# A change to a kernel

A Trainium2 kernel in raw Bass. Each change is traced through the code before it is run; then its result is given, and at the end why.

## The inputs

From the reference program:

~~~python
kernel_name = 'mk_dlrm_tower_d1_rec_r8_418a2e'
~~~

The reference program's inputs, by name, type and shape:

~~~text
dense_ctx: float32 [2048, 16]
ids: int32 [2048, 32]
tbl_0: float32 [1000, 16]
tbl_1: float32 [125000, 16]
tbl_2: float32 [12500, 16]
tbl_3: float32 [1000, 16]
tbl_4: float32 [1000, 16]
tbl_5: float32 [1250, 16]
tbl_6: float32 [125000, 16]
tbl_7: float32 [125000, 16]
tbl_8: float32 [12500, 16]
tbl_9: float32 [1000, 16]
tbl_10: float32 [125000, 16]
tbl_11: float32 [12500, 16]
tbl_12: float32 [1250, 16]
tbl_13: float32 [12500, 16]
tbl_14: float32 [1250, 16]
tbl_15: float32 [125000, 16]
tbl_16: float32 [1250, 16]
tbl_17: float32 [12500, 16]
tbl_18: float32 [1000, 16]
tbl_19: float32 [1250, 16]
tbl_20: float32 [1000, 16]
tbl_21: float32 [1000, 16]
tbl_22: float32 [12500, 16]
tbl_23: float32 [125000, 16]
tbl_24: float32 [12500, 16]
tbl_25: float32 [12500, 16]
tbl_26: float32 [125000, 16]
tbl_27: float32 [1000, 16]
tbl_28: float32 [12500, 16]
tbl_29: float32 [1250, 16]
tbl_30: float32 [1000, 16]
tbl_31: float32 [1250, 16]
W_top1: float32 [208, 512]
b_top1: float32 [512]
W_top2: float32 [512, 256]
b_top2: float32 [256]
W_top3: float32 [256, 1]
L0_rec_W0: float32 [32, 32, 64]
L0_rec_W1: float32 [32, 64, 64]
L0_rec_W2: float32 [32, 64, 64]
~~~

## The kernel

This version passes the check below.

~~~python
from contextlib import ExitStack
import concourse.bass as bass
from concourse import mybir
import numpy as np
ALU = mybir.AluOpType
ACT = mybir.ActivationFunctionType
AX_X = mybir.AxisListType.X
F32 = mybir.dt.float32
I32 = mybir.dt.int32
P = 128
FIELDS = 32
DIM = 16
K = 64
BATCH = 2048
Q = P // FIELDS
SB = 64
STEPS = BATCH // SB
COLS = SB * DIM
BLK = COLS // 2
XI = COLS // Q // DIM
TILES = BATCH // P
C0 = 5
HALF = FIELDS // 2
CL = FIELDS * K // P
NT = CL // 2
NA = C0
NB = NT - NA
DVE_STEP = 2 * CL
H1, H2 = 512, 256
DENSE = 16
TOP = K + DENSE
GROUPS_L1 = [(0, 3), (3, 2), (5, 3), (8, 3), (11, 2), (13, 2), (15, 1)]
GROUPS_L2 = [(0, 2), (2, 3), (5, 3), (8, 3), (11, 2), (13, 3)]
GATHERED_BEFORE = [48, 56, 75, 94, 112]
MLP1_AFTER, MLP2_AFTER = 9, 13
def gathers_before(s):
    n = GATHERED_BEFORE[s] if s < len(GATHERED_BEFORE) else XI * (s + 3)
    return min(n, XI * STEPS)
def z_before(s):
    return 0 if s == 0 else 3 * s - 2
def build_kernel(nc, ids, table, first_row, dense_t, w0_mh, w0_hm, w1, w2, w_top1, b_top1, w_top2,
                 b_top2, w_top3, scratch, y):
    with ExitStack() as ctx:
        def sb(name, shape, dt=F32):
            return ctx.enter_context(nc.sbuf_tensor(name, shape, dt))
        def psum(name, shape, dt=F32):
            return ctx.enter_context(nc.psum_tensor(name, shape, dt))
        def sem(name):
            return ctx.enter_context(nc.semaphore(name))
        ids_s = sb("ids_s", [P, STEPS * XI], I32)
        first_s = sb("first_s", [P, 1], I32)
        x_rows = sb("x_rows", [P, 2, XI * DIM])
        spread_a = sb("spread_a", [P, 3, NA, COLS])
        spread_b = sb("spread_b", [P, 2, NB, COLS])
        q_tile = sb("q_tile", [P, COLS])
        p_dve = sb("p_dve", [P, CL, COLS])
        p_l0 = sb("p_l0", [P, C0, COLS])
        out_l = sb("out_l", [P, 3, BLK])
        z = sb("z", [P, 2, 3, 2, SB // 2])
        z_all = sb("z_all", [P, 2, P])
        h1 = sb("h1", [P, H1 // P, P])
        h2 = sb("h2", [P, H2 // P, P])
        y_row = sb("y_row", [1, P])
        w0_b = sb("w0_b", [P, C0 - 1, K])
        w0_s = sb("w0_s", [P, C0, K])
        w0_lb = sb("w0_lb", [HALF, K])
        w1_s = sb("w1_s", [P, CL, K])
        w2_s = sb("w2_s", [P, CL, K])
        wt1 = sb("wt1", [P, 2, H1])
        wt2 = sb("wt2", [P, H1 // P, H2])
        wt3 = sb("wt3", [P, H2 // P])
        bt1 = sb("bt1", [P, H1 // P])
        bt2 = sb("bt2", [P, H2 // P])
        acc = [psum(f"acc{n}", [P, BLK]) for n in range(3)]
        mlp_acc = psum("mlp_acc", [P, H1])
        xa = psum("xa", [P, COLS])
        xb = psum("xb", [P, COLS])
        ids_loaded = sem("ids_loaded")
        ids_rest_loaded = sem("ids_rest_loaded")
        w_loaded = sem("w_loaded")
        ids_ready = sem("ids_ready")
        w0_ready = sem("w0_ready")
        gathered = [sem(f"gathered{u}") for u in range(2)]
        x_stored = sem("x_stored")
        q_loaded = sem("q_loaded")
        a_loaded = [sem(f"a_loaded{u}") for u in range(3)]
        b_loaded = [sem(f"b_loaded{u}") for u in range(2)]
        l0_made = sem("l0_made")
        l0_used = sem("l0_used")
        dve_made = sem("dve_made")
        dve_used = sem("dve_used")
        x1a_ready = sem("x1a_ready")
        x1b_ready = sem("x1b_ready")
        x2a_ready = sem("x2a_ready")
        x2b_ready = sem("x2b_ready")
        out_ready = [sem(f"out{n}_ready") for n in range(3)]
        z_made = sem("z_made")
        z_moved = sem("z_moved")
        dense_loaded = sem("dense_loaded")
        mlp_made = sem("mlp_made")
        mlp_done = sem("mlp_done")
        y_stored = sem("y_stored")
        CONSTS = [
            (w0_s[:, 0:C0 - 1, :], w0_mh[0:(C0 - 1) * P].rearrange("(c p) k -> p c k", p=P)),
            (w0_b[:], w0_hm[0:(C0 - 1) * P].rearrange("(c p) k -> p c k", p=P)),
            (w0_s[0:HALF, C0 - 1, :], w0_mh[(C0 - 1) * P:]), (w0_lb[:], w0_hm[(C0 - 1) * P:]),
            (w1_s[:], w1.rearrange("(c p) k -> p c k", p=P)),
            (w2_s[:], w2.rearrange("(c p) k -> p c k", p=P)),
            (wt2[:], w_top2.rearrange("(c p) n -> p c n", p=P)),
            (wt3[:], w_top3), (bt1[:], b_top1), (bt2[:], b_top2),
            (wt1[:, 0, :], w_top1[0:P]), (wt1[0:TOP, 1, :], w_top1[P:]),
        ]
        LOADED = 16 * len(CONSTS)
        FIRST_IDS = 2 * XI
        block = ctx.enter_context(nc.Block())
        @block.sync
        def _(sp):
            def store_x(s):
                sp.wait_ge(gathered[s % 2], 16 * XI * (s // 2 + 1))
                for first in 0, FIELDS:
                    dst = scratch[s, first:first + FIELDS, :].rearrange("m (j n) -> (m j) n", j=Q)
                    sp.dma_start(dst, x_rows[:, s % 2, :]).then_inc(x_stored, 16)
            def load_tiles(s, dst, first_tile, n, signal):
                for q in range(Q):
                    first = scratch[s, Q * first_tile + q:Q * first_tile + q + 1, :]
                    src = bass.AP(first.tensor, first.offset, [[COLS, FIELDS], [Q * COLS, n], [1, COLS]])
                    sp.dma_start(dst[q * FIELDS:(q + 1) * FIELDS], src).then_inc(signal, 16)
            def load_a(s):
                if s >= 3:
                    sp.wait_ge(dve_made, DVE_STEP * (s - 2))
                sp.wait_ge(x_stored, 32 * (s + 1))
                load_tiles(s, spread_a[:, s % 3], 0, NA, a_loaded[s % 3])
            def load_b(s):
                if s >= 2:
                    sp.wait_ge(dve_made, DVE_STEP * (s - 1))
                load_tiles(s, spread_b[:, s % 2], NA, NB, b_loaded[s % 2])
            def load_q(s):
                if s >= 1:
                    sp.wait_ge(l0_made, C0 * s)
                for q in range(Q):
                    sp.dma_start(q_tile[q * FIELDS:(q + 1) * FIELDS, :],
                                 scratch[s, 0:FIELDS, :]).then_inc(q_loaded, 16)
            sp.dma_start(ids_s[:, 0:FIRST_IDS], ids[:, 0:FIRST_IDS]).then_inc(ids_loaded, 16)
            sp.dma_start(first_s[:], first_row).then_inc(ids_loaded, 16)
            sp.dma_start(ids_s[:, FIRST_IDS:], ids[:, FIRST_IDS:]).then_inc(ids_rest_loaded, 16)
            for dst, src in CONSTS:
                sp.dma_start(dst, src).then_inc(w_loaded, 16)
            store_x(0)
            sp.wait_ge(x_stored, 32)
            load_q(0)
            load_a(0)
            load_b(0)
            store_x(1)
            load_a(1)
            load_q(1)
            store_x(2)
            for s in range(STEPS - 1):
                if s + 2 < STEPS:
                    load_a(s + 2)
                load_b(s + 1)
                if s + 2 < STEPS:
                    load_q(s + 2)
                if s + 3 < STEPS:
                    store_x(s + 3)
        @block.gpsimd
        def _(pool):
            def gather(n):
                s, i = divmod(n, XI)
                if n == 0:
                    pool.wait_ge(ids_ready, 1)
                if n == FIRST_IDS:
                    pool.wait_ge(ids_ready, 2)
                if i == 0 and s >= 2:
                    pool.wait_ge(x_stored, 32 * (s - 1))
                nc.gpsimd.indirect_dma_start(
                    out=x_rows[:, s % 2, i * DIM:(i + 1) * DIM], out_offset=None, in_=table,
                    in_offset=bass.IndirectOffsetOnAxis(ap=ids_s[:, n:n + 1], axis=0),
                ).then_inc(gathered[s % 2], 16)
            def first_layer_products(s):
                pool.wait_ge(q_loaded, 16 * Q * (s + 1))
                pool.wait_ge(a_loaded[s % 3], 16 * Q * (s // 3 + 1))
                pool.wait_ge(l0_used, C0 * s)
                for c, n, rows in (0, 2, P), (2, 2, P), (4, 1, HALF):
                    q = q_tile[0:rows, :].rearrange("p (o n) -> p o n", o=1).broadcast_to([rows, n, COLS])
                    nc.gpsimd.tensor_tensor(p_l0[0:rows, c:c + n, :], spread_a[0:rows, s % 3, c:c + n, :],
                                            q, ALU.mult).then_inc(l0_made, n)
            made = 0
            for s in range(STEPS - 1):
                for n in range(made, gathers_before(s)):
                    gather(n)
                made = gathers_before(s)
                first_layer_products(s + 1)
        @block.scalar
        def _(act):
            def relu_a(n, signal):
                for b in range(2):
                    for to in 0, K:
                        last = nc.scalar.activation(xa[to:to + K, b * BLK:(b + 1) * BLK],
                                                    acc[n][b * K:(b + 1) * K, :], ACT.Relu)
                    last.then_inc(signal, 1)
            def relu_b(n, signal):
                for b in range(2):
                    lo, hi = acc[n][b * K:b * K + FIELDS, :], acc[n][b * K + FIELDS:(b + 1) * K, :]
                    for q in range(Q):
                        last = nc.scalar.activation(
                            xb[q * FIELDS:(q + 1) * FIELDS, b * BLK:(b + 1) * BLK],
                            hi if q % 2 == 0 else lo, ACT.Relu)
                    last.then_inc(signal, 1)
            def x1_a(s):
                act.wait_ge(l0_used, C0 * (s + 1))
                if s > 0:
                    act.wait_ge(dve_made, DVE_STEP * (s - 1) + CL + NT)
                relu_a(0, x1a_ready)
            def out_0(s):
                if s > 0:
                    act.wait_ge(z_made, z_before(s))
                nc.scalar.activation(out_l[:, 0, :], acc[0][:], ACT.Relu).then_inc(out_ready[0], 1)
            def x1_b(s):
                if s > 0:
                    act.wait_ge(dve_made, DVE_STEP * s)
                relu_b(0, x1b_ready)
            def x2_a(s):
                act.wait_ge(dve_used, DVE_STEP * s + CL)
                relu_a(1, x2a_ready)
            def x2_b(s):
                relu_b(1, x2b_ready)
            def out_1(s):
                if s > 0:
                    act.wait_ge(z_made, z_before(s) + 2)
                nc.scalar.activation(out_l[:, 1, :], acc[1][:], ACT.Relu).then_inc(out_ready[1], 1)
            def out_2(s):
                act.wait_ge(dve_used, DVE_STEP * (s + 1))
                if s > 0:
                    act.wait_ge(z_made, z_before(s) + 1)
                nc.scalar.activation(out_l[:, 2, :], acc[2][:], ACT.Relu).then_inc(out_ready[2], 1)
            def move_z(t):
                act.wait_ge(z_made, z_before(2 * t + 2) + 2)
                for to, k, n in (0, 0, 0), (K, 0, 1), (0, 1, 2):
                    to_cols = z_all[to:to + K, k, :].rearrange("p (u b i) -> p b u i", u=2, b=2)
                    for b in range(2):
                        last = nc.scalar.activation(to_cols[:, b], z[b * K:(b + 1) * K, t % 2, n],
                                                    ACT.Copy)
                last.then_inc(z_moved, 1)
            def load_dense(t):
                act.dma_start(z_all[K:TOP, 1, :], dense_t[:, t * P:(t + 1) * P]).then_inc(dense_loaded, 16)
            def mlp1(t):
                act.wait_ge(mlp_made, 3 * t + 1)
                for n in range(H1 // P):
                    last = nc.scalar.activation(h1[:, n, :], mlp_acc[:, n * P:(n + 1) * P], ACT.Relu,
                                                bias=bt1[:, n:n + 1])
                last.then_inc(mlp_done, 1)
                if t + 1 < TILES:
                    load_dense(t + 1)
            def mlp2(t):
                act.wait_ge(mlp_made, 3 * t + 2)
                for n in range(H2 // P):
                    last = nc.scalar.activation(h2[:, n, :], mlp_acc[:, n * P:(n + 1) * P], ACT.Relu,
                                                bias=bt2[:, n:n + 1])
                last.then_inc(mlp_done, 1)
            def mlp3(t):
                act.wait_ge(mlp_made, 3 * t + 3)
                if t > 0:
                    act.wait_ge(y_stored, 16 * t)
                nc.scalar.activation(y_row[:], mlp_acc[0:1, 0:P], ACT.Copy).then_inc(mlp_done, 1)
                act.wait_ge(mlp_done, 3 * t + 3)
                act.dma_start(y[:, t * P:(t + 1) * P], y_row[:]).then_inc(y_stored, 16)
            load_dense(0)
            act.wait_ge(w_loaded, LOADED)
            x1_a(0)
            out_0(0)
            for s in range(STEPS):
                t = s // 2 - 1 if s % 2 == 0 and s >= 2 else None
                x1_b(s)
                if s > 0:
                    out_2(s - 1)
                if s % 2 == 1 and s >= 3:
                    mlp3(s // 2 - 1)
                x2_a(s)
                x2_b(s)
                out_1(s)
                if t is not None:
                    move_z(t)
                if s + 1 < STEPS:
                    x1_a(s + 1)
                    out_0(s + 1)
                if t is not None:
                    mlp1(t)
                    mlp2(t)
            out_2(STEPS - 1)
            move_z(TILES - 1)
            mlp1(TILES - 1)
            mlp2(TILES - 1)
            mlp3(TILES - 1)
            act.wait_ge(y_stored, 16 * TILES)
        @block.vector
        def _(dve):
            def over(x, n, rows=P):
                return x.rearrange("p (o n) -> p o n", o=1).broadcast_to([rows, n, x.shape[1]])
            def tiles(s, c, n):
                c = c % NT
                return spread_a[:, s % 3, c:c + n] if c < NA else spread_b[:, s % 2, c - NA:c - NA + n]
            def slots_free(i, n):
                if i + n > CL:
                    dve.wait_ge(dve_used, i + n - CL)
            def products(s, layer_from, c, n):
                i = DVE_STEP * s + layer_from + c
                slots_free(i, n)
                x = xa if c < NT else xb
                nc.vector.tensor_tensor(p_dve[:, c:c + n, :], tiles(s, c, n), over(x[:], n),
                                        ALU.mult).then_inc(dve_made, n)
            def layer1(s):
                for c, n in GROUPS_L1:
                    if c == 0:
                        dve.wait_ge(x1a_ready, 2 * (s + 1))
                        dve.wait_ge(a_loaded[s % 3], 16 * Q * (s // 3 + 1))
                    if c == NA:
                        dve.wait_ge(b_loaded[s % 2], 16 * Q * (s // 2 + 1))
                    if c == NT:
                        dve.wait_ge(x1b_ready, 2 * (s + 1))
                    products(s, 0, c, n)
            def layer2(s):
                (_, n), *others = GROUPS_L2
                slots_free(DVE_STEP * s + CL, n)
                for b in range(2):
                    cols = slice(b * BLK, (b + 1) * BLK)
                    dve.wait_ge(x2a_ready, 2 * s + b + 1)
                    last = nc.vector.tensor_tensor(p_dve[:, 0:n, cols], tiles(s, 0, n)[:, :, cols],
                                                   over(xa[:, cols], n), ALU.mult)
                last.then_inc(dve_made, n)
                for c, n in others:
                    if c == NT:
                        dve.wait_ge(x2b_ready, 2 * (s + 1))
                    products(s, CL, c, n)
            def sums(s, n):
                if n == 0 and s % 2 == 0 and s >= 4:
                    dve.wait_ge(z_moved, s // 2 - 1)
                dve.wait_ge(out_ready[n], s + 1)
                nc.vector.reduce_sum(z[:, s // 2 % 2, n, s % 2, :],
                                     out_l[:, n, :].rearrange("p (i d) -> p i d", d=DIM),
                                     AX_X).then_inc(z_made, 1)
            dve.wait_ge(ids_loaded, 32)
            nc.vector.tensor_tensor(ids_s[:, 0:FIRST_IDS], ids_s[:, 0:FIRST_IDS],
                                    first_s[:].broadcast_to([P, FIRST_IDS]), ALU.add).then_inc(ids_ready, 1)
            dve.wait_ge(ids_rest_loaded, 16)
            nc.vector.tensor_tensor(ids_s[:, FIRST_IDS:], ids_s[:, FIRST_IDS:],
                                    first_s[:].broadcast_to([P, STEPS * XI - FIRST_IDS]),
                                    ALU.add).then_inc(ids_ready, 1)
            dve.wait_ge(w_loaded, LOADED)
            for part in (w0_s[FIELDS:K, 0, :], w0_b[FIELDS:K, 0, :]), (w0_s[K:, 0, :], w0_b[K:, 0, :]), \
                    (w0_s[:, 1:C0 - 1, :], w0_b[:, 1:, :]), (w0_s[0:HALF, C0 - 1, :], w0_lb[:]):
                nc.vector.tensor_tensor(part[0], part[0], part[1], ALU.add).then_inc(w0_ready, 1)
            dve.wait_ge(q_loaded, 16 * Q)
            dve.wait_ge(a_loaded[0], 16 * Q)
            for c, n, rows in (0, 2, P), (2, 2, P), (4, 1, HALF):
                nc.vector.tensor_tensor(p_l0[0:rows, c:c + n, :], spread_a[0:rows, 0, c:c + n, :],
                                        over(q_tile[0:rows, :], n, rows), ALU.mult).then_inc(l0_made, n)
            for s in range(STEPS):
                layer1(s)
                if s > 0:
                    sums(s - 1, 2)
                    sums(s - 1, 1)
                sums(s, 0)
                layer2(s)
            sums(STEPS - 1, 1)
            sums(STEPS - 1, 2)
        @block.tensor
        def _(pe):
            def contract(n, w, prod, start, stop):
                for b in range(2):
                    last = nc.tensor.matmul(acc[n][b * K:(b + 1) * K, :], w,
                                            prod[:, b * BLK:(b + 1) * BLK], start=start, stop=stop)
                return last
            def layer0(s):
                for c in range(C0):
                    rows = P if c < C0 - 1 else HALF
                    if c == 0 and s > 0:
                        pe.wait_ge(x1b_ready, 2 * s)
                        pe.wait_ge(out_ready[0], s)
                    pe.wait_ge(l0_made, C0 * s + c + 1)
                    contract(0, w0_s[0:rows, c, :], p_l0[0:rows, c, :], c == 0, c == C0 - 1
                             ).then_inc(l0_used, 1)
            def chunk(s, layer, c):
                w = w1_s if layer == 1 else w2_s
                if c == 0 and s > 0:
                    pe.wait_ge(out_ready[layer], s)
                pe.wait_ge(dve_made, DVE_STEP * s + CL * (layer - 1) + c + 1)
                contract(layer, w[:, c, :], p_dve[:, c, :], c == 0, c == CL - 1).then_inc(dve_used, 1)
            def mlp1(t):
                pe.wait_ge(z_moved, t + 1)
                pe.wait_ge(dense_loaded, 16 * (t + 1))
                if t > 0:
                    pe.wait_ge(mlp_done, 3 * t)
                for n in range(H1 // P):
                    cols = slice(n * P, (n + 1) * P)
                    nc.tensor.matmul(mlp_acc[:, cols], wt1[:, 0, cols], z_all[:, 0, :],
                                     start=True, stop=False)
                    last = nc.tensor.matmul(mlp_acc[:, cols], wt1[0:TOP, 1, cols], z_all[0:TOP, 1, :],
                                            start=False, stop=True)
                last.then_inc(mlp_made, 1)
            def mlp2(t):
                pe.wait_ge(mlp_done, 3 * t + 1)
                for n in range(H2 // P):
                    cols = slice(n * P, (n + 1) * P)
                    for k in range(H1 // P):
                        last = nc.tensor.matmul(mlp_acc[:, cols], wt2[:, k, cols], h1[:, k, :],
                                                start=(k == 0), stop=(k == H1 // P - 1))
                last.then_inc(mlp_made, 1)
            def mlp3(t):
                pe.wait_ge(mlp_done, 3 * t + 2)
                for k in range(H2 // P):
                    last = nc.tensor.matmul(mlp_acc[0:1, 0:P], wt3[:, k:k + 1], h2[:, k, :],
                                            start=(k == 0), stop=(k == H2 // P - 1))
                last.then_inc(mlp_made, 1)
            pe.wait_ge(w_loaded, LOADED)
            pe.wait_ge(w0_ready, 4)
            layer0(0)
            for s in range(STEPS):
                t = s // 2 - 1 if s % 2 == 0 and s >= 2 else None
                for c in range(CL):
                    chunk(s, 1, c)
                if 0 < s < STEPS - 1:
                    layer0(s + 1)
                for c in range(CL):
                    chunk(s, 2, c)
                    if s == 0 and c == NT:
                        layer0(1)
                    if t is not None and c == MLP1_AFTER:
                        mlp1(t)
                    if t is not None and c == MLP2_AFTER:
                        mlp2(t)
                if t is not None:
                    mlp3(t)
            mlp1(TILES - 1)
            mlp2(TILES - 1)
            mlp3(TILES - 1)
def pairs():
    delta, m = np.divmod(np.arange(FIELDS * HALF), FIELDS)
    delta = np.concatenate([delta, np.full(HALF, HALF)])
    m = np.concatenate([m, np.arange(HALF)])
    return m, (m + delta) % FIELDS
def layer_rows():
    c, p = np.divmod(np.arange(CL * P), P)
    m = (p % FIELDS + Q * (c % NT) + p // FIELDS) % FIELDS
    h = (p + FIELDS * (c // NT)) % K
    return m * K + h
def kernel(**inputs):
    import concourse.bacc as bacc
    from concourse.bass_utils import run_bass_kernel_spmd
    raw = {k: np.asarray(v) for k, v in inputs.items()}
    m, h = pairs()
    w0 = raw["L0_rec_W0"]
    tables = [raw[f"tbl_{f}"] for f in range(FIELDS)]
    starts = np.cumsum([0] + [len(t) for t in tables[:-1]]).astype(np.int32)
    arrays = dict(
        ids=raw["ids"].reshape(STEPS, Q, XI, FIELDS).transpose(3, 1, 0, 2).reshape(P, STEPS * XI),
        table=np.concatenate(tables), first_row=np.repeat(starts, Q)[:, None],
        dense_t=raw["dense_ctx"].T, w0_mh=w0[m, h], w0_hm=w0[h, m],
        w1=raw["L0_rec_W1"].reshape(FIELDS * K, K)[layer_rows()],
        w2=raw["L0_rec_W2"].reshape(FIELDS * K, K)[layer_rows()],
        w_top1=raw["W_top1"], b_top1=raw["b_top1"].reshape(H1 // P, P).T,
        w_top2=raw["W_top2"], b_top2=raw["b_top2"].reshape(H2 // P, P).T,
        w_top3=raw["W_top3"].reshape(H2 // P, P).T,
    )
    arrays = {f"in_{k}": np.ascontiguousarray(v) for k, v in arrays.items()}
    nc = bacc.Bacc("TRN2", target_bir_lowering=False, num_devices=1)
    aps = {k[3:]: nc.dram_tensor(k, v.shape, mybir.dt.from_np(v.dtype), kind="ExternalInput").ap()
           for k, v in arrays.items()}
    y = nc.dram_tensor("y", (1, BATCH), F32, kind="ExternalOutput").ap()
    scratch = nc.dram_tensor("x0_of_steps", (STEPS, 2 * FIELDS, COLS), F32, kind="Internal").ap()
    build_kernel(nc, scratch=scratch, y=y, **aps)
    result = run_bass_kernel_spmd(nc, [arrays], core_ids=[0])
    return result.results[0]["y"].reshape(BATCH, 1)
~~~

## The check

Each version is built for the chip and then run in the instruction-level simulator with its race detector on. The run must end, and the outputs must be finite and agree with the reference within bounds. A version can fail by a data race, a semaphore race, a deadlock, NaN or inf, wrong values, a read of memory that it has not written, or a refusal by the build. The simulator fills memory that was never written with NaN and refuses most reads of bytes that still belong to an earlier tile.

## Change 1, to the kernel above

~~~diff
--- before.py
+++ after.py
@@ -20,22 +20,28 @@
 XI = COLS // Q // DIM
 TILES = BATCH // P
 C0 = 5
-HALF = FIELDS // 2
+CP = C0 - 1
 CL = FIELDS * K // P
 NT = CL // 2
-NA = C0
+NA = CP
 NB = NT - NA
-DVE_STEP = 2 * CL
+POOL_CHUNK = NT - 1
+CD = CL - 1
+DVE_STEP = 2 * CD
 H1, H2 = 512, 256
 DENSE = 16
 TOP = K + DENSE
-GROUPS_L1 = [(0, 3), (3, 2), (5, 3), (8, 3), (11, 2), (13, 2), (15, 1)]
-GROUPS_L2 = [(0, 2), (2, 3), (5, 3), (8, 3), (11, 2), (13, 3)]
-GATHERED_BEFORE = [48, 56, 75, 94, 112]
+GROUPS_L1 = [(0, 4), (4, 3), (8, 2), (10, 2), (12, 1), (13, 1), (14, 1), (15, 1)]
+GROUPS_L2 = [(0, 2), (2, 2), (4, 3), (8, 4), (12, 4)]
+POOL_AFTER_L1, POOL_AFTER_L2 = 9, 11
+GATHERED_BEFORE = [48, 57, 74, 91, 108, 125, 142]
+LATE = 4
 MLP1_AFTER, MLP2_AFTER = 9, 13
 def gathers_before(s):
     n = GATHERED_BEFORE[s] if s < len(GATHERED_BEFORE) else XI * (s + 3)
     return min(n, XI * STEPS)
+def dve_slot(c):
+    return c if c < POOL_CHUNK else c - 1
 def z_before(s):
     return 0 if s == 0 else 3 * s - 2
 def build_kernel(nc, ids, table, first_row, dense_t, w0_mh, w0_hm, w1, w2, w_top1, b_top1, w_top2,
@@ -53,7 +59,9 @@
         spread_a = sb("spread_a", [P, 3, NA, COLS])
         spread_b = sb("spread_b", [P, 2, NB, COLS])
         q_tile = sb("q_tile", [P, COLS])
-        p_dve = sb("p_dve", [P, CL, COLS])
+        p_dve = sb("p_dve", [P, CD, COLS])
+        p_pool = sb("p_pool", [P, COLS])
+        x_s = sb("x_s", [P, COLS])
         p_l0 = sb("p_l0", [P, C0, COLS])
         out_l = sb("out_l", [P, 3, BLK])
         z = sb("z", [P, 2, 3, 2, SB // 2])
@@ -61,9 +69,8 @@
         h1 = sb("h1", [P, H1 // P, P])
         h2 = sb("h2", [P, H2 // P, P])
         y_row = sb("y_row", [1, P])
-        w0_b = sb("w0_b", [P, C0 - 1, K])
+        w0_b = sb("w0_b", [P, CP, K])
         w0_s = sb("w0_s", [P, C0, K])
-        w0_lb = sb("w0_lb", [HALF, K])
         w1_s = sb("w1_s", [P, CL, K])
         w2_s = sb("w2_s", [P, CL, K])
         wt1 = sb("wt1", [P, 2, H1])
@@ -86,9 +93,13 @@
         a_loaded = [sem(f"a_loaded{u}") for u in range(3)]
         b_loaded = [sem(f"b_loaded{u}") for u in range(2)]
         l0_made = sem("l0_made")
+        squares_made = sem("squares_made")
         l0_used = sem("l0_used")
         dve_made = sem("dve_made")
         dve_used = sem("dve_used")
+        pool_made = sem("pool_made")
+        pool_used = sem("pool_used")
+        xs_ready = sem("xs_ready")
         x1a_ready = sem("x1a_ready")
         x1b_ready = sem("x1b_ready")
         x2a_ready = sem("x2a_ready")
@@ -101,9 +112,9 @@
         mlp_done = sem("mlp_done")
         y_stored = sem("y_stored")
         CONSTS = [
-            (w0_s[:, 0:C0 - 1, :], w0_mh[0:(C0 - 1) * P].rearrange("(c p) k -> p c k", p=P)),
-            (w0_b[:], w0_hm[0:(C0 - 1) * P].rearrange("(c p) k -> p c k", p=P)),
-            (w0_s[0:HALF, C0 - 1, :], w0_mh[(C0 - 1) * P:]), (w0_lb[:], w0_hm[(C0 - 1) * P:]),
+            (w0_s[:, 0:CP, :], w0_mh[0:CP * P].rearrange("(c p) k -> p c k", p=P)),
+            (w0_b[:], w0_hm.rearrange("(c p) k -> p c k", p=P)),
+            (w0_s[0:FIELDS, CP, :], w0_mh[CP * P:]),
             (w1_s[:], w1.rearrange("(c p) k -> p c k", p=P)),
             (w2_s[:], w2.rearrange("(c p) k -> p c k", p=P)),
             (wt2[:], w_top2.rearrange("(c p) n -> p c n", p=P)),
@@ -122,7 +133,8 @@
                     sp.dma_start(dst, x_rows[:, s % 2, :]).then_inc(x_stored, 16)
             def load_tiles(s, dst, first_tile, n, signal):
                 for q in range(Q):
-                    first = scratch[s, Q * first_tile + q:Q * first_tile + q + 1, :]
+                    o = Q * first_tile + q + 1
+                    first = scratch[s, o:o + 1, :]
                     src = bass.AP(first.tensor, first.offset, [[COLS, FIELDS], [Q * COLS, n], [1, COLS]])
                     sp.dma_start(dst[q * FIELDS:(q + 1) * FIELDS], src).then_inc(signal, 16)
             def load_a(s):
@@ -136,7 +148,8 @@
                 load_tiles(s, spread_b[:, s % 2], NA, NB, b_loaded[s % 2])
             def load_q(s):
                 if s >= 1:
-                    sp.wait_ge(l0_made, C0 * s)
+                    sp.wait_ge(l0_made, CP * s)
+                    sp.wait_ge(squares_made, s)
                 for q in range(Q):
                     sp.dma_start(q_tile[q * FIELDS:(q + 1) * FIELDS, :],
                                  scratch[s, 0:FIELDS, :]).then_inc(q_loaded, 16)
@@ -180,16 +193,33 @@
                 pool.wait_ge(q_loaded, 16 * Q * (s + 1))
                 pool.wait_ge(a_loaded[s % 3], 16 * Q * (s // 3 + 1))
                 pool.wait_ge(l0_used, C0 * s)
-                for c, n, rows in (0, 2, P), (2, 2, P), (4, 1, HALF):
-                    q = q_tile[0:rows, :].rearrange("p (o n) -> p o n", o=1).broadcast_to([rows, n, COLS])
-                    nc.gpsimd.tensor_tensor(p_l0[0:rows, c:c + n, :], spread_a[0:rows, s % 3, c:c + n, :],
-                                            q, ALU.mult).then_inc(l0_made, n)
-            made = 0
-            for s in range(STEPS - 1):
-                for n in range(made, gathers_before(s)):
+                q = q_tile[:].rearrange("p (o n) -> p o n", o=1).broadcast_to([P, 2, COLS])
+                for c in 0, 2:
+                    nc.gpsimd.tensor_tensor(p_l0[:, c:c + 2, :], spread_a[:, s % 3, c:c + 2, :],
+                                            q, ALU.mult).then_inc(l0_made, 2)
+            def product(s, layer):
+                n = 2 * s + layer - 1
+                pool.wait_ge(xs_ready, n + 1)
+                if layer == 1:
+                    pool.wait_ge(b_loaded[s % 2], 16 * Q * (s // 2 + 1))
+                if n > 0:
+                    pool.wait_ge(pool_used, n)
+                nc.gpsimd.tensor_tensor(p_pool[:], spread_b[:, s % 2, POOL_CHUNK - NA, :], x_s[:],
+                                        ALU.mult).then_inc(pool_made, 1)
+            for n in range(gathers_before(0)):
+                gather(n)
+            product(0, 1)
+            for s in range(STEPS):
+                if s + 1 < STEPS:
+                    first_layer_products(s + 1)
+                late = max(gathers_before(s), gathers_before(s + 1) - LATE)
+                for n in range(gathers_before(s), late):
                     gather(n)
-                made = gathers_before(s)
-                first_layer_products(s + 1)
+                product(s, 2)
+                for n in range(late, gathers_before(s + 1)):
+                    gather(n)
+                if s + 1 < STEPS:
+                    product(s + 1, 1)
         @block.scalar
         def _(act):
             def relu_a(n, signal):
@@ -206,10 +236,25 @@
                             xb[q * FIELDS:(q + 1) * FIELDS, b * BLK:(b + 1) * BLK],
                             hi if q % 2 == 0 else lo, ACT.Relu)
                     last.then_inc(signal, 1)
+            def squares(s):
+                act.wait_ge(q_loaded, 16 * Q * (s + 1))
+                if s > 0:
+                    act.wait_ge(l0_used, C0 * s)
+                nc.scalar.activation(p_l0[0:FIELDS, CP, :], q_tile[0:FIELDS, :],
+                                     ACT.Square).then_inc(squares_made, 1)
+            def x_for_pool(s, layer):
+                n = 2 * s + layer - 1
+                if n > 0:
+                    act.wait_ge(pool_made, n)
+                for b in range(2):
+                    for to in 0, K:
+                        last = nc.scalar.activation(x_s[to:to + K, b * BLK:(b + 1) * BLK],
+                                                    acc[layer - 1][b * K:(b + 1) * K, :], ACT.Relu)
+                last.then_inc(xs_ready, 1)
             def x1_a(s):
                 act.wait_ge(l0_used, C0 * (s + 1))
                 if s > 0:
-                    act.wait_ge(dve_made, DVE_STEP * (s - 1) + CL + NT)
+                    act.wait_ge(dve_made, DVE_STEP * (s - 1) + CD + POOL_CHUNK)
                 relu_a(0, x1a_ready)
             def out_0(s):
                 if s > 0:
@@ -220,7 +265,7 @@
                     act.wait_ge(dve_made, DVE_STEP * s)
                 relu_b(0, x1b_ready)
             def x2_a(s):
-                act.wait_ge(dve_used, DVE_STEP * s + CL)
+                act.wait_ge(dve_used, DVE_STEP * s + CD)
                 relu_a(1, x2a_ready)
             def x2_b(s):
                 relu_b(1, x2b_ready)
@@ -266,7 +311,9 @@
                 act.dma_start(y[:, t * P:(t + 1) * P], y_row[:]).then_inc(y_stored, 16)
             load_dense(0)
             act.wait_ge(w_loaded, LOADED)
+            squares(0)
             x1_a(0)
+            x_for_pool(0, 1)
             out_0(0)
             for s in range(STEPS):
                 t = s // 2 - 1 if s % 2 == 0 and s >= 2 else None
@@ -275,13 +322,17 @@
                     out_2(s - 1)
                 if s % 2 == 1 and s >= 3:
                     mlp3(s // 2 - 1)
+                if s + 1 < STEPS:
+                    squares(s + 1)
                 x2_a(s)
                 x2_b(s)
+                x_for_pool(s, 2)
                 out_1(s)
                 if t is not None:
                     move_z(t)
                 if s + 1 < STEPS:
                     x1_a(s + 1)
+                    x_for_pool(s + 1, 1)
                     out_0(s + 1)
                 if t is not None:
                     mlp1(t)
@@ -294,19 +345,19 @@
             act.wait_ge(y_stored, 16 * TILES)
         @block.vector
         def _(dve):
-            def over(x, n, rows=P):
-                return x.rearrange("p (o n) -> p o n", o=1).broadcast_to([rows, n, x.shape[1]])
+            def over(x, n):
+                return x.rearrange("p (o n) -> p o n", o=1).broadcast_to([P, n, x.shape[1]])
             def tiles(s, c, n):
                 c = c % NT
                 return spread_a[:, s % 3, c:c + n] if c < NA else spread_b[:, s % 2, c - NA:c - NA + n]
             def slots_free(i, n):
-                if i + n > CL:
-                    dve.wait_ge(dve_used, i + n - CL)
+                if i + n > CD:
+                    dve.wait_ge(dve_used, i + n - CD)
             def products(s, layer_from, c, n):
-                i = DVE_STEP * s + layer_from + c
-                slots_free(i, n)
+                to = dve_slot(c)
+                slots_free(DVE_STEP * s + layer_from + to, n)
                 x = xa if c < NT else xb
-                nc.vector.tensor_tensor(p_dve[:, c:c + n, :], tiles(s, c, n), over(x[:], n),
+                nc.vector.tensor_tensor(p_dve[:, to:to + n, :], tiles(s, c, n), over(x[:], n),
                                         ALU.mult).then_inc(dve_made, n)
             def layer1(s):
                 for c, n in GROUPS_L1:
@@ -320,7 +371,7 @@
                     products(s, 0, c, n)
             def layer2(s):
                 (_, n), *others = GROUPS_L2
-                slots_free(DVE_STEP * s + CL, n)
+                slots_free(DVE_STEP * s + CD, n)
                 for b in range(2):
                     cols = slice(b * BLK, (b + 1) * BLK)
                     dve.wait_ge(x2a_ready, 2 * s + b + 1)
@@ -330,7 +381,7 @@
                 for c, n in others:
                     if c == NT:
                         dve.wait_ge(x2b_ready, 2 * (s + 1))
-                    products(s, CL, c, n)
+                    products(s, CD, c, n)
             def sums(s, n):
                 if n == 0 and s % 2 == 0 and s >= 4:
                     dve.wait_ge(z_moved, s // 2 - 1)
@@ -346,14 +397,15 @@
                                     first_s[:].broadcast_to([P, STEPS * XI - FIRST_IDS]),
                                     ALU.add).then_inc(ids_ready, 1)
             dve.wait_ge(w_loaded, LOADED)
-            for part in (w0_s[FIELDS:K, 0, :], w0_b[FIELDS:K, 0, :]), (w0_s[K:, 0, :], w0_b[K:, 0, :]), \
-                    (w0_s[:, 1:C0 - 1, :], w0_b[:, 1:, :]), (w0_s[0:HALF, C0 - 1, :], w0_lb[:]):
+            for part in (w0_s[:, 0:CP - 1, :], w0_b[:, 0:CP - 1, :]), \
+                    (w0_s[0:K, CP - 1, :], w0_b[0:K, CP - 1, :]), \
+                    (w0_s[K:P - FIELDS, CP - 1, :], w0_b[K:P - FIELDS, CP - 1, :]):
                 nc.vector.tensor_tensor(part[0], part[0], part[1], ALU.add).then_inc(w0_ready, 1)
             dve.wait_ge(q_loaded, 16 * Q)
             dve.wait_ge(a_loaded[0], 16 * Q)
-            for c, n, rows in (0, 2, P), (2, 2, P), (4, 1, HALF):
-                nc.vector.tensor_tensor(p_l0[0:rows, c:c + n, :], spread_a[0:rows, 0, c:c + n, :],
-                                        over(q_tile[0:rows, :], n, rows), ALU.mult).then_inc(l0_made, n)
+            for c in 0, 2:
+                nc.vector.tensor_tensor(p_l0[:, c:c + 2, :], spread_a[:, 0, c:c + 2, :],
+                                        over(q_tile[:], 2), ALU.mult).then_inc(l0_made, 2)
             for s in range(STEPS):
                 layer1(s)
                 if s > 0:
@@ -372,19 +424,27 @@
                 return last
             def layer0(s):
                 for c in range(C0):
-                    rows = P if c < C0 - 1 else HALF
+                    rows = P if c < CP else FIELDS
                     if c == 0 and s > 0:
                         pe.wait_ge(x1b_ready, 2 * s)
                         pe.wait_ge(out_ready[0], s)
-                    pe.wait_ge(l0_made, C0 * s + c + 1)
+                    if c < CP:
+                        pe.wait_ge(l0_made, CP * s + c + 1)
+                    else:
+                        pe.wait_ge(squares_made, s + 1)
                     contract(0, w0_s[0:rows, c, :], p_l0[0:rows, c, :], c == 0, c == C0 - 1
                              ).then_inc(l0_used, 1)
             def chunk(s, layer, c):
                 w = w1_s if layer == 1 else w2_s
                 if c == 0 and s > 0:
                     pe.wait_ge(out_ready[layer], s)
-                pe.wait_ge(dve_made, DVE_STEP * s + CL * (layer - 1) + c + 1)
-                contract(layer, w[:, c, :], p_dve[:, c, :], c == 0, c == CL - 1).then_inc(dve_used, 1)
+                i = dve_slot(c)
+                pe.wait_ge(dve_made, DVE_STEP * s + CD * (layer - 1) + i + 1)
+                contract(layer, w[:, c, :], p_dve[:, i, :], c == 0, c == CL - 1).then_inc(dve_used, 1)
+            def pool_chunk(s, layer):
+                w = w1_s if layer == 1 else w2_s
+                pe.wait_ge(pool_made, 2 * s + layer)
+                contract(layer, w[:, POOL_CHUNK, :], p_pool[:], False, False).then_inc(pool_used, 1)
             def mlp1(t):
                 pe.wait_ge(z_moved, t + 1)
                 pe.wait_ge(dense_loaded, 16 * (t + 1))
@@ -412,16 +472,22 @@
                                             start=(k == 0), stop=(k == H2 // P - 1))
                 last.then_inc(mlp_made, 1)
             pe.wait_ge(w_loaded, LOADED)
-            pe.wait_ge(w0_ready, 4)
+            pe.wait_ge(w0_ready, 3)
             layer0(0)
             for s in range(STEPS):
                 t = s // 2 - 1 if s % 2 == 0 and s >= 2 else None
                 for c in range(CL):
-                    chunk(s, 1, c)
+                    if c != POOL_CHUNK:
+                        chunk(s, 1, c)
+                    if c == POOL_AFTER_L1:
+                        pool_chunk(s, 1)
                 if 0 < s < STEPS - 1:
                     layer0(s + 1)
                 for c in range(CL):
-                    chunk(s, 2, c)
+                    if c != POOL_CHUNK:
+                        chunk(s, 2, c)
+                    if c == POOL_AFTER_L2:
+                        pool_chunk(s, 2)
                     if s == 0 and c == NT:
                         layer0(1)
                     if t is not None and c == MLP1_AFTER:
@@ -434,13 +500,12 @@
             mlp2(TILES - 1)
             mlp3(TILES - 1)
 def pairs():
-    delta, m = np.divmod(np.arange(FIELDS * HALF), FIELDS)
-    delta = np.concatenate([delta, np.full(HALF, HALF)])
-    m = np.concatenate([m, np.arange(HALF)])
-    return m, (m + delta) % FIELDS
+    delta, m = np.divmod(np.arange(CP * P), FIELDS)
+    m = np.concatenate([m, np.arange(FIELDS)])
+    return m, (m + np.concatenate([delta + 1, np.zeros(FIELDS, int)])) % FIELDS
 def layer_rows():
     c, p = np.divmod(np.arange(CL * P), P)
-    m = (p % FIELDS + Q * (c % NT) + p // FIELDS) % FIELDS
+    m = (p % FIELDS + Q * (c % NT) + p // FIELDS + 1) % FIELDS
     h = (p + FIELDS * (c // NT)) % K
     return m * K + h
 def kernel(**inputs):
@@ -454,7 +519,7 @@
     arrays = dict(
         ids=raw["ids"].reshape(STEPS, Q, XI, FIELDS).transpose(3, 1, 0, 2).reshape(P, STEPS * XI),
         table=np.concatenate(tables), first_row=np.repeat(starts, Q)[:, None],
-        dense_t=raw["dense_ctx"].T, w0_mh=w0[m, h], w0_hm=w0[h, m],
+        dense_t=raw["dense_ctx"].T, w0_mh=w0[m, h], w0_hm=w0[h, m][:CP * P],
         w1=raw["L0_rec_W1"].reshape(FIELDS * K, K)[layer_rows()],
         w2=raw["L0_rec_W2"].reshape(FIELDS * K, K)[layer_rows()],
         w_top1=raw["W_top1"], b_top1=raw["b_top1"].reshape(H1 // P, P).T,
~~~

### Trace

1. The diff, in order.
- Constants: `CP`=4, `NA`=4, `NB`=4, `POOL_CHUNK`=7, `CD`=15, `DVE_STEP`=30, new groups, gather counts, `LATE`, `dve_slot`.
- Buffers: `p_dve` has 15 slots; `p_pool` and `x_s` are new; `w0_lb` goes.
- Semaphores: `squares_made`, `pool_made`, `pool_used`, `xs_ready`.
- SP: `CONSTS`, `load_tiles` offset plus 1, `load_q` waits.
- Pool: four first-layer products, `product(s, layer)`, regrouped gathers.
- ACT: `squares`, `x_for_pool`, counts in `x1_a` and `x2_a`.
- DVE: slots, weight sums, step-0 products.
- PE: `layer0` waits, `chunk` slots, `pool_chunk`.
- Host: `pairs`, `layer_rows`, `w0_hm` cut to 512 rows.

2. Indices. `CL`=16 and `NT`=8. Tile c, partition 32q+m, holds field m+4c+q+1. The largest scratch row is 20+4·3+31=63, and scratch has 64. `layer_rows` has the same +1. In `pairs`, deltas run 1..16. Delta 16 names each pair twice (m and m+16), and the weight sums skip partitions 96..127 of chunk 3, so each direction counts once. The last 32 rows are the squares with w0[m,m]. The values agree.

3. Slots. `GROUPS_L1` covers 0..6 and 8..15; `GROUPS_L2` covers the same set. `dve_slot(8)`=7 and `dve_slot(15)`=14. Group (8,4) takes slots 7..10 and tiles 0..3 of `spread_a`; (12,4) takes tiles 0..3 of `spread_b`. `slots_free` waits for `dve_used` of i+n-15, and PE uses chunks in that order. Reuse is closed.

4. Space: `spread_a` loses 12 KiB, `spread_b` gains 8, `p_dve` loses 4, `p_pool` and `x_s` add 8. The net is zero, and `w0_lb` is removed. PSUM stays at 3+1+2+2=8 banks. Pool operands `spread_b`, `x_s`, `p_pool` are all SBUF, which suits the Trainium skill's PSUM page: GpSimd has no PSUM access.

5. Are `x_s` and `p_pool` safe? `x_for_pool` waits `pool_made` n before rewriting `x_s`; `product` waits `xs_ready` n+1. `product` waits `pool_used` n before rewriting `p_pool`; `pool_chunk` waits `pool_made` 2s+layer. First trip: n=0, xs_ready 1, pool_made 1, pool_used 1. Last: n=63 waits 64 and 63. Each counter has one incrementing engine. Closed.

6. Could `x_for_pool` read an accumulator too late or too early? For layer 1, `x1_a` has waited `l0_used` 5(s+1). For layer 2, `x2_a` has waited `dve_used` 30s+15, after chunk 15; `pool_chunk(s, 1)` stands after chunk 9, and matmuls complete in program order. The rewrites wait `out_ready[0]` or `out_ready[1]`, signalled after `x_for_pool` on ACT. `pool_chunk` uses start False inside an opened group, so it accumulates.

7. Squares. `squares(s)` waits `q_loaded` and `l0_used` 5s; PE waits `squares_made` s+1; `load_q` waits `l0_made` 4s and `squares_made` s, so both readers of `q_tile` are covered. `w0_s[0:32, 4]` is loaded by `CONSTS`. Closed.

8. Does the new order deadlock? `squares(s+1)` stands before `x2_a(s)` and needs `load_q(s+1)`, hence stored x of step s+1, hence 16(s+2) gathers. At s=2 that is 64: Pool iteration 1 issues 57..69 before `product(1, 2)`. At s=8 it is 160, issued in iteration 6 after `product(6, 2)`, which needs only ACT step 6. A gather of step k+3 waits for stored step k+1, and SP stores that in iteration k-2. No cycle appears.

9. `spread_a` reuse: `load_a(s)` waits `dve_made` 30(s-2). DVE's products of step s-3 rest on `l0_used`, which rests on Pool's first-layer products. Closed.

10. `spread_b` reuse: Pool now reads it too, through `spread_b[:, s % 2, POOL_CHUNK - NA, :]`. `load_b(s)` still has only `sp.wait_ge(dve_made, DVE_STEP * (s - 1))`. Does this cover `product(s-2, 2)`? DVE's last group of layer 2 waits only `dve_used` 30(s-2)+15, the end of layer 1, plus `x2a_ready` and `x2b_ready`; ACT gives both before `x_for_pool(s-2, 2)`. So `dve_made` does not include Pool's layer-2 read.

11. Is there an indirect order? In SP iteration s-1, `load_a(s+1)` comes first and waits for stored x of step s+1, whose last gathers follow `product(s-2, 2)` on Pool. For s=2: 64 gathers are needed, and 53 onward come after `product(0, 2)`. For s=30: all 512 are needed; `gathers_before(28)`=496 and `gathers_before(29)`=512, so iteration 28 issues 508..511 after `product(28, 2)`. This link rests on Pool issue order alone. The Trainium skill's GPSIMD page says a following Pool instruction can start on one core while another still works on the previous one, so the link is no completion wait, though it may be accepted as one.

12. The last trip, s=31, in SP iteration 30: `if s + 2 < STEPS` is false, so no `load_a` precedes `load_b(31)`. The gathers ended in Pool iteration 28. The earlier `load_q(31)` waits `l0_made` 124 and `squares_made` 31, and `first_layer_products(30)` precedes `product(29, 2)` on Pool. `load_b(31)` itself waits `dve_made` 900, the end of DVE layer 2 of step 29.

13. Does any chain to 900 hold `pool_made` 60, the end of `product(29, 2)`? `sums(29, 0)` needs `out_0(29)`, after `x_for_pool(29, 1)`, which waits only `pool_made` 58. `pool_made` 60 is awaited by `x_for_pool(30, 1)` and `pool_chunk(29, 2)`; neither precedes 900. So the DMA into `spread_b[:, 1, 3]` for step 31 and Pool's read of that slot for step 29 have no order.

14. Forecast: certain in the ordering graph is the unordered pair of `load_b(31)` and `product(29, 2)`; earlier trips hang on gather issue order only. No deadlock, space or value fault was found. A race detector that judges by order should report a data race; only one that needs overlap in time would let it go.

Verdict before the run: it fails with a data race (chance of passing: 15 in 100).

### Result

The version failed with a data race.

~~~text
RaceCondition: Single-core race (core 0)
WRITE(spread_b) without proper synchronization with prior op READ(spread_b) which is Pool instruction #189, but this WRITE is only synchronized with Pool instructions through #174. The current op is SDMA packets on HWDGE queue of SP (qSPDynamicHW) engines 0,1,2,3,4,5,6,7,8,9,10,11,12,13,14,15 (#142 on engine 0).
Prior Instruction I-1262 :  PL TensorTensor wait:S[pool_used]>=13 out=[dt.float32@p_pool_set:[[1024, 128], [1, 1024]]] in=[dt.float32@spread_b_set+3072:[[8192, 128], [1, 1024]], dt.float32@x_s_set:[[1024, 128], [1, 1024]]] op=AluOpType.mult  update:S[pool_made]++1
Current Instruction I-245 :  SP DMACopy wait:S[dve_made]>=210 out=[dt.float32@spread_b_set:[[8192, 32], [1024, 4], [1, 1024]]] in=[dt.float32@x0_of_steps_set+541696:[[1024, 32], [4096, 4], [1, 1024]]] queue=qSPDynamicHW mode=Copy oob_is_err=True cce_op=AluOpType.bypass single_packet=False ant_dge_precooked=True  update:S[b_loaded0]+=16
~~~

## Trying a fix

Step 10 found the fault. `dve_made` 210 makes the write `load_b(8)` and `pool_used` 13 makes the read `product(6, 2)`, so the pair shows at step 8 already. `load_b(s)` needs `pool_made` 2(s-1), here 14, that read's completion.

~~~diff
--- before.py
+++ after.py
@@ -146,4 +146,5 @@
                 if s >= 2:
                     sp.wait_ge(dve_made, DVE_STEP * (s - 1))
+                    sp.wait_ge(pool_made, 2 * (s - 1))
                 load_tiles(s, spread_b[:, s % 2], NA, NB, b_loaded[s % 2])
             def load_q(s):
~~~

`pool_made` 2(s-1) counts both products of step s-2, the last Pool readers of that `spread_b` half; for s=31 it is 60. The new risk is a deadlock: `load_b(s+1)` now waits for `product(s-1, 2)`. That product needs tiles, `q_tile` rows and stored x from earlier SP iterations, so no cycle appears. Other Pool reads have counted releases. A second hidden fault is the remaining doubt. Chance of passing: 90 in 100.

The patched version passed the check.

The pass confirms the order from Pool's completion count to the refill and shows no deadlock; the patched version was not run on a chip. The patch cures the fault and keeps the whole change. It gives up only a refill ahead of Pool's layer-2 read, though the SP instructions queued behind `load_b` also wait. The printed code shows no other place to mend.

## Why change 1 failed

The rule is in the Trainium skill's GPSIMD page: the start of a later Pool instruction does not show that an earlier one has completed on every core.

The refills `load_b(2)` to `load_b(7)` were covered by accident: `load_a(s+1)` precedes `load_b(s)` and needs gather 16(s+2)-1, which Pool issued only after `product(s-1, 1)` had waited for `pool_used` of `product(s-2, 2)`. For s=8 it is 159, the last gather of iteration 6, which follows `product(6, 2)` in issue order only.

On a chip, whether the DMA arrives early enough to spoil the read was not run.

The trace in hindsight. The forecast was right. Step 10 decided it; step 13's pair at s=31 lacks an order too, though the check stopped first at s=8.

Step 11 is false in "This link rests on Pool issue order alone" for s=2: gather 63 belongs to Pool iteration 1, which starts at 57, and `product(1, 1)` has by then waited `pool_used` 2. Step 14's "earlier trips hang on gather issue order only" fails likewise for s=2 to 7; it holds from 8 to 30.

The first result settles step 11's open doubt: the detector does not accept issue order through a gather as completion of `product`. The patched version adds the completion wait and passes.

To carry over. When a change gives a second engine a read of a double-buffered tile, check that the refill is ordered after that read's completion, by a wait on that engine's own count or on a count that can rise only after it, and test trips past any special-cased schedule table, where an accidental order may stop.
